# A change to a kernel

A Trainium2 kernel in raw Bass. Each change is traced through the code before it is run; then its result is given, and at the end why.

## The inputs

From the reference program:

~~~python
kernel_name = 'mk_vit_tower_d1_tok_img1024_r4_b8f14a'
~~~

The reference program's inputs, by name, type and shape:

~~~text
x: float32 [64, 3, 64, 64]
L0_tok_W: float32 [256, 768]
L0_tok_b: float32 [256]
L0_tok_pos_emb: float32 [16, 256]
L0_attn_W_DQ: float32 [128, 16]
L0_attn_W_UQ: float32 [16, 128]
L0_attn_W_DKV: float32 [256, 16]
L0_attn_W_UKV: float32 [32, 256]
L0_attn_W_QR: float32 [64, 16]
L0_attn_W_KR: float32 [64, 16]
L0_attn_W_O: float32 [16, 16]
L0_attn_q_norm_w: float32 [16]
L0_attn_k_norm_w: float32 [16]
L0_ffn_W1: float32 [4, 256, 1024]
L0_ffn_b1: float32 [4, 1024]
L0_ffn_W2: float32 [4, 1024, 256]
L0_ffn_b2: float32 [4, 256]
L0_ffn_Wu: float32 [256, 1]
L0_ffn_bu: float32 [1]
~~~

## The kernel

This version passes the check below. Parts that the changes do not touch are left out, as marked.

~~~python
from contextlib import ExitStack
import numpy as np
import concourse.bass as bass
from concourse import mybir
F32 = mybir.dt.float32
F32R = mybir.dt.float32r
ALU = mybir.AluOpType
ACT = mybir.ActivationFunctionType
AXX = mybir.AxisListType.X
P = 128
D = 256
NC_ = D // P
H, HD = 16, 16
HC = P // HD
T = 16
IMGS = 64
TOK = IMGS * T
GROUPS = TOK // P
GI = P // T
HALF_GROUPS = GROUPS // 2
HT = TOK // 2
KF = 768 // P
E = 4
FF = 1024
FC = FF // P
CLS = 4
LN_EPS = 1e-5
RMS_EPS = 1.1920929e-07
SCALE = HD ** -0.5
MASKED = -1e30
LN3 = float(np.log(3.0))
THRESH = [None, -LN3, 0.0, LN3]
XR = 3
UNITS = [(0, 0), (1, 0), (0, 1), (1, 1), (2, 0), (2, 1), (3, 0), (3, 1)]
STAGES = 8
STEPS = STAGES * HALF_GROUPS
SETUP = {}
# ... lines 38 to 42 left out
SETUP_W = _at
KEEP = {}
_at = 0
for _n, _w in (("pos", 256), ("wq", 256), ("wu", 256), ("b1", 32), ("bu", 1), ("ident", 128),
               ("block", HC), ("causal", T)):
    KEEP[_n] = (_at, _at + _w)
    _at += _w
KEEP_W = _at
def build(nc, x, wtok, setup, keep, w1, w2, b2, out, h2s, ws):
    with ExitStack() as ctx:
        def sb(name, shape, dt=F32):
            return ctx.enter_context(nc.sbuf_tensor(name, shape, dt))
        def sem(name):
            return ctx.enter_context(nc.semaphore(name))
        keep_sb = sb("keep_sb", [P, KEEP_W])
# ... lines 58 to 60 left out
        wbd = sb("wbd", [P, 4, P])
        u_sb = sb("u_sb", [P, 2, P])
        wqk = sb("wqk", [P, D])
# ... lines 64 to 75 left out
        hres = sb("hres", [P, 4, D])
        normed = sb("normed", [P, 4, D])
        kbuf = sb("kbuf", [P, 4, D])
        tbuf = sb("tbuf", [P, 4, 2, P])
        qkt = sb("qkt", [P, 4, 4, P])
        vx = sb("vx", [P, 4, H, HD + 1])
        bd = sb("bd", [P, 2, 2, HC, P])
        sq = bd[:, :, 0, :, :].rearrange("p r h t -> p r (h t)")[:, :, 0:2 * D].rearrange("p r (c f) -> p r c f", c=2)
        bnst = sb("bnst", [P, 4, 6])
        mv = sb("mv", [P, 2 * GROUPS, 2])
        ve = sb("ve", [P, 2 * GROUPS])
        rstd = sb("rstd", [P, 2 * GROUPS])
        neghalf = sb("neghalf", [P, 2 * H])
        ssq = sb("ssq", [P, 4, 2 * H])
        rinv = sb("rinv", [P, 4, 2 * H])
        mx = sb("mx", [P, 4, 2 * GI])
        rsum = sb("rsum", [P, 4, H])
        zr = sb("zr", [P, GROUPS])
# ... lines 94 to 96 left out
        wmix = sb("wmix", [P, GROUPS, 4])
        def kp(name):
            a, b = KEEP[name]
            return keep_sb[:, a:b]
        def st(name, rows=P):
            a, b = SETUP[name]
            return raw[0:rows, a:b]
        bank = [ctx.enter_context(nc.psum_tensor(f"bank{i}", [P, 512], F32)) for i in range(8)]
        projb = bank
        ld_keep, ld_setup, ld_wtok, ld_b2 = sem("ld_keep"), sem("ld_setup"), sem("ld_wtok"), sem("ld_b2")
# ... lines 107 to 112 left out
        setup_pe, setup_u, setup_done, ones_ready = sem("setup_pe"), sem("setup_u"), sem("setup_done"), sem("ones_ready")
        patch_done, hnt_done, proj_done, qkt_done = sem("patch_done"), sem("hnt_done"), sem("proj_done"), sem("qkt_done")
        score_done, pt_done, ctx_done, x2t_done = sem("score_done"), sem("pt_done"), sem("ctx_done"), sem("x2t_done")
        stats_ready, hn_ready, hnt_ready = sem("stats_ready"), sem("hn_ready"), sem("hnt_ready")
        sq_ready, v_ready, ssq_ready, rinv_ready = sem("sq_ready"), sem("v_ready"), sem("ssq_ready"), sem("rinv_ready")
        qk_ready, qkt_ready = sem("qk_ready"), sem("qkt_ready")
        qbd0_ready, qbd1_ready = sem("qbd0_ready"), sem("qbd1_ready")
        s_ready, p_ready, pt_ready = sem("s_ready"), sem("p_ready"), sem("pt_ready")
        pbd0_ready, pbd1_ready = sem("pbd0_ready"), sem("pbd1_ready")
        stats2_ready, x2_ready = sem("stats2_ready"), sem("x2_ready")
# ... lines 123 to 128 left out
        def wslots(m):
            s = (m // 2) % 2
            hi, lo = ((w2h, w2l) if m % 2 else (w1h, w1l))
            return (hi[s][:, :, :].rearrange("p a b -> p (a b)"), lo[s][:, :, :].rearrange("p a b -> p (a b)"))
        EARLY = {8 + i: (i // 4, i % 4) for i in range(16)}
# ... lines 134 to 145 left out
        def qbd(g, c):
            o = bd[:, g % 2, c, :, :].rearrange("p b (h q) -> p b h q", h=HC)
            a = qkt[:, g % 4, c, :].rearrange("p (b q) -> p b q", b=GI).unsqueeze(2).to_broadcast([P, GI, HC, T])
            m = kp("block").unsqueeze(1).unsqueeze(3).to_broadcast([P, GI, HC, T])
            return o, a, m
        def pbd(g, c):
            o = bd[:, g % 2, c, :, :].rearrange("p h (b q) -> p h b q", b=GI)
            a = tbuf[:, g % 4, c, :].rearrange("p (h q) -> p h q", h=HC).unsqueeze(2).to_broadcast([P, HC, GI, T])
            m = kp("block").unsqueeze(1).unsqueeze(3).to_broadcast([P, HC, GI, T])
            return o, a, m
        def wait_bd_free(eng, s, g):
            gg = g % 4
            if s == 3:
                if gg >= 2:
                    eng.wait_ge(score_done, g - 1)
                elif g >= 4:
                    eng.wait_ge(ctx_done, g - 1)
            elif gg < 2:
                eng.wait_ge(score_done, g + 3)
            else:
                eng.wait_ge(ctx_done, g - 1)
        block = ctx.enter_context(nc.Block())
        @block.sync
        def _(sp):
            def load_x(g):
                if g >= XR:
                    sp.wait_ge(patch_done, g - XR + 1)
                sp.dma_start(xt[:, g % XR, :, :], x[g]).then_inc(ld_x[g % XR], 16)
            def load_raw(m):
                if m == 0:
                    sp.wait_ge(setup_done, 1)
                else:
                    sp.wait_ge(wl_ready, 4 * m)
                e = m // 2
                if m % 2 == 0:
                    sp.dma_start(raw[:, :].rearrange("p (c f) -> p c f", c=NC_),
                                 w1[e].rearrange("(c p) f -> p c f", p=P)).then_inc(ld_raw, 16)
                else:
                    sp.dma_start(raw[:, :].rearrange("p (c f) -> p c f", c=FC),
                                 w2[e].rearrange("(c p) f -> p c f", p=P)).then_inc(ld_raw, 16)
            def load_acc(hf):
                for gg in range(4):
                    sp.wait_ge(st_h2[gg], 16 * (hf + 1))
                sp.wait_ge(st_w, 16 * (hf + 1))
                rows = h2s[hf * HT:(hf + 1) * HT, :].rearrange("(b j i) d -> j b i d", j=CLS, i=4)
                wrows = ws[hf * HT:(hf + 1) * HT, :].rearrange("(b j i) d -> j b i d", j=CLS, i=4)
                for j in range(CLS):
                    sp.dma_start(acc[:, hf * CLS + j, :], rows[j]).then_inc(ld_acc[hf], 16)
                    sp.dma_start(wcls[:, hf * CLS + j, :], wrows[j]).then_inc(ld_acc[hf], 16)
            sp.dma_start(keep_sb[:, :], keep).then_inc(ld_keep, 16)
            sp.dma_start(raw[:, 0:SETUP_W], setup).then_inc(ld_setup, 16)
            load_x(0)
# ... lines 198 to 207 left out
            load_x(6)
            load_raw(3)
# ... lines 210 to 222 left out
        def _(pe):
            ident = kp("ident")
            def mm(o, a, b, first, last, group=True):
                return pe.matmul(o, a, b, start=first, stop=last, skip_group_check=not group)
            def setup_products():
                pe.wait_ge(ld_keep, 16)
                pe.wait_ge(ld_setup, 16)
                for c in range(2):
                    r = mm(bank[5][:, c * P:(c + 1) * P], st("wuv", HD)[:, c * P:(c + 1) * P], st("wo", HD), True, True)
# ... lines 232 to 235 left out
                mm(bank[4][:, 2 * P:3 * P], st("wkr", 64), st("wqr", 64), True, True)
                pe.wait_ge(setup_u, 1)
                for c in range(2):
                    r = mm(bank[4][:, 3 * P:4 * P], st("wdkv")[:, c * P:(c + 1) * P], u_sb[:, c, :], c == 0, c == 1)
                r.then_inc(setup_pe, 1)
            def step(s, g):
                gg, base = g % 4, g - g % 4
                if s == 0:
                    pe.wait_ge(ld_x[g % XR], 16 * (g // XR + 1))
                    if g == 0:
                        pe.wait_ge(ld_wtok, 16)
                    if g >= 4:
                        pe.wait_ge(x2tl_ready, g - 3)
                    for c in range(KF):
                        r = mm(bank[gg][:, 0:D], xt[:, g % XR, c, :], wtok_sb[:, c, :], c == 0, c == KF - 1)
                    r.then_inc(patch_done, 1)
                elif s == 1:
                    pe.wait_ge(hn_ready, g + 1)
                    for c in range(NC_):
                        r = pe.transpose(bank[gg][:, c * P:(c + 1) * P], normed[:, gg, c * P:(c + 1) * P], ident)
                    r.then_inc(hnt_done, 1)
                elif s == 2:
                    if g == 0:
                        pe.wait_ge(setup_done, 1)
                    pe.wait_ge(hnt_ready, base + 2 * (gg % 2) + 2 if gg < 2 else g + 1)
                    if gg >= 2:
                        pe.wait_ge(qk_ready, g - 1)
                    for c in range(NC_):
                        r = mm(bank[2 * (g % 2) + c][:, :], tbuf[:, gg, c, :],
                               wbd[:, :, :].rearrange("p a b -> p (a b)"), True, True)
                    r.then_inc(proj_done, 1)
                elif s == 3:
                    pe.wait_ge(qk_ready, base + 3 + gg // 2)
                    for c in range(NC_):
                        pe.transpose(bank[gg][:, c * P:(c + 1) * P], normed[:, gg, c * P:(c + 1) * P], ident)
                    for c in range(NC_):
                        r = pe.transpose(bank[gg][:, (2 + c) * P:(3 + c) * P], kbuf[:, gg, c * P:(c + 1) * P], ident)
                    r.then_inc(qkt_done, 1)
                elif s == 4:
                    pe.wait_ge(qbd0_ready, g + 1)
                    pe.wait_ge(qbd1_ready, g + 1)
                    for c in range(NC_):
                        for b in range(GI):
                            o = (c * GI + b) * T
                            r = mm(bank[gg][:, o:o + T], bd[:, g % 2, c, b, :],
                                   qkt[:, gg, 2 + c, b * T:(b + 1) * T], True, True)
                    r.then_inc(score_done, 1)
                elif s == 5:
                    pe.wait_ge(p_ready, g + 1)
                    for c in range(NC_):
                        r = pe.transpose(bank[gg][:, c * P:(c + 1) * P], kbuf[:, gg, c * P:(c + 1) * P], ident)
                    r.then_inc(pt_done, 1)
                elif s == 6:
                    pe.wait_ge(pbd0_ready, g + 1)
                    pe.wait_ge(pbd1_ready, g + 1)
                    for h in range(H):
                        r = mm(bank[gg][:, h * (HD + 1):(h + 1) * (HD + 1)], bd[:, g % 2, h // HC, h % HC, :],
                               vx[:, gg, h, :], True, True)
                    r.then_inc(ctx_done, 1)
                else:
                    pe.wait_ge(x2_ready, g + 1)
                    for c in range(NC_):
                        r = pe.transpose(bank[gg][:, c * P:(c + 1) * P], normed[:, gg, c * P:(c + 1) * P], ident)
                    r.then_inc(x2t_done, 1)
            def layer1(n, fc):
                e, hf = UNITS[n]
                k = n * FC + fc
                if fc == 0:
                    pe.wait_ge(wl_ready, 4 * (2 * e + 1))
                    pe.wait_ge(x2tl_ready, 4 * (hf + 1))
                if k >= 2:
                    pe.wait_ge(hid_ready, k - 1)
                f = slice(fc * P, (fc + 1) * P)
                ps = bank[4 + k % 2]
# ... lines 310 to 314 left out
            def layer2(n, fc):
                e, hf = UNITS[n]
                if fc == 0:
                    pe.wait_ge(wl_ready, 4 * (2 * e + 2))
                    if n:
                        pe.wait_ge(acc_ready, 2 * n)
                pe.wait_ge(hidl_ready, n * FC + fc + 1)
                for j in range(CLS):
                    t = slice(j * P, (j + 1) * P)
# ... lines 324 to 341 left out
        def _(act):
            def step(s, g):
                gg = g % 4
                if s == 1:
                    act.wait_ge(hnt_done, g + 1)
                    act.activation(tbuf[:, gg, :, :], bank[gg][:, 0:D].rearrange("p (a b) -> p a b", a=2),
                                   ACT.Copy).then_inc(hnt_ready, 1)
                elif s == 2:
                    act.wait_ge(proj_done, g + 1)
                    if g >= 2:
                        act.wait_ge(ssq_ready, g - 1)
                    for c in range(NC_):
                        r = act.activation(sq[:, g % 2, c, :], bank[2 * (g % 2) + c][:, 0:2 * P], ACT.Square)
                    r.then_inc(sq_ready, 1)
                    if g == 0:
                        act.wait_ge(ones_ready, 1)
                    for c in range(NC_):
                        r = act.activation(vx[:, gg, c * HC:(c + 1) * HC, 0:HD],
                                           bank[2 * (g % 2) + c][:, 3 * P:4 * P].rearrange("p (h d) -> p h d", h=HC),
                                           ACT.Copy)
                    r.then_inc(v_ready, 1)
                elif s == 3:
                    act.wait_ge(qkt_done, g + 1)
                    act.activation(qkt[:, gg, :, :], bank[gg][:, :].rearrange("p (a b) -> p a b", a=4),
                                   ACT.Copy).then_inc(qkt_ready, 1)
                elif s == 4:
                    act.wait_ge(s_ready, g + 1)
                    act.activation(kbuf[:, gg, :], kbuf[:, gg, :], ACT.Exp).then_inc(p_ready, 1)
                elif s == 5:
                    act.wait_ge(pt_done, g + 1)
                    act.activation(tbuf[:, gg, :, :], bank[gg][:, 0:D].rearrange("p (a b) -> p a b", a=2),
                                   ACT.Copy).then_inc(pt_ready, 1)
                elif s == 6:
                    act.wait_ge(stats2_ready, g + 1)
                    act.dma_start(h2s[g * P:(g + 1) * P, :], hres[:, gg, :]).then_inc(st_h2[gg], 16)
                elif s == 7:
                    act.wait_ge(x2t_done, g + 1)
                    for c in range(NC_):
                        r = act.activation(
                            x2t_h[:, c, g // 4, :].rearrange("p (j g b i) -> p g b j i", j=CLS, g=4, i=4)[:, gg],
                            bank[gg][:, c * P:(c + 1) * P].rearrange("p (b j i) -> p b j i", j=CLS, i=4), ACT.Copy)
                    r.then_inc(x2th_ready, 1)
            def routing(hf):
                gs = slice(4 * hf, 4 * hf + 4)
                act.wait_ge(z_ready, hf + 1)
                act.activation(ez[:, gs], zt[:, gs], ACT.Exp, scale=-1.0).then_inc(ez_ready, 1)
                act.wait_ge(wmix_ready, hf + 1)
                act.dma_start(ws[hf * HT:(hf + 1) * HT, :].rearrange("(g p) i -> p g i", p=P),
                              wmix[:, gs, :]).then_inc(st_w, 16)
            def split_hi(m, quarter):
                act.wait_ge(ld_raw, 16 * (m + 1))
                wait_slot_free(act, m)
                f = slice(quarter * 512, (quarter + 1) * 512)
                act.activation(wslots(m)[0][:, f], raw[:, f], ACT.Copy).then_inc(wh_ready, 1)
            def hidden(n, fc):
                e, _ = UNITS[n]
                k = n * FC + fc
                act.wait_ge(l1_done, k + 1)
                if k >= 2:
                    act.wait_ge(hidl_ready, k - 1)
                b1 = kp("b1")[:, e * FC + fc:e * FC + fc + 1]
                act.activation(hid_h[:, fc, :], bank[4 + k % 2][:, :], ACT.Relu, bias=b1)
                act.activation(hid[:, k % 2, :], bank[4 + k % 2][:, :], ACT.Relu, bias=b1).then_inc(hid_ready, 1)
            for q in range(STEPS):
                step(q // 4, q % 4)
# ... lines 407 to 420 left out
        def _(pool):
            chained = [0]
            def link(ins):
                chained[0] += 1
                ins.then_inc(pool_chain, 1)
                pool.wait_ge(pool_chain, chained[0])
            def rsqrt(o, a, w):
                return pool.tensor_tensor(o, a, neghalf[:, 0:w], ALU.pow)
            def normalise(g, at, ready):
                gg = g % 4
                link(rsqrt(rstd[:, at:at + 1], ve[:, at:at + 1], 1))
                pool.tensor_scalar(normed[:, gg, :], hres[:, gg, :], mv[:, at, 0:1], rstd[:, at:at + 1],
                                   ALU.subtract, ALU.mult).then_inc(ready, 1)
            def spread(g, src, ready):
                pool.tensor_tensor(*src(g, 1), ALU.mult).then_inc(ready, 1)
            def step(s, g):
                gg = g % 4
                if s == 0:
                    pool.wait_ge(stats_ready, g + 1)
                    normalise(g, g, hn_ready)
                elif s == 2:
                    pool.wait_ge(ssq_ready, g + 1)
                    rsqrt(rinv[:, gg, :], ssq[:, gg, :], 2 * H).then_inc(rinv_ready, 1)
                elif s == 3:
                    pool.wait_ge(qkt_ready, g + 1)
                    wait_bd_free(pool, s, g)
                    spread(g, qbd, qbd1_ready)
                elif s == 5:
                    pool.wait_ge(pt_ready, g + 1)
                    wait_bd_free(pool, s, g)
                    spread(g, pbd, pbd1_ready)
                elif s == 6:
                    pool.wait_ge(stats2_ready, g + 1)
                    normalise(g, GROUPS + g, x2_ready)
            def split_lo(m, quarter):
                pool.wait_ge(wh_ready, 4 * m + quarter + 1)
                hi, lo = wslots(m)
                f = slice(quarter * 512, (quarter + 1) * 512)
                pool.tensor_tensor(lo[:, f], raw[:, f], hi[:, f].bitcast(F32), ALU.subtract).then_inc(wl_ready, 1)
            pool.memset(neghalf[:, :], -0.5).then_inc(ones_ready, 1)
            link(pool.memset(vx[:, :, :, :].rearrange("p a b c -> p (a b c)"), 1.0))
# ... lines 462 to 472 left out
        def _(dve):
            chained = [0]
            def link(ins):
                chained[0] += 1
                ins.then_inc(dve_chain, 1)
                dve.wait_ge(dve_chain, chained[0])
            def setup_weights():
                dve.wait_ge(setup_pe, 1)
                dve.tensor_copy(u_sb[:, :, :].rearrange("p a b -> p (a b)"), bank[5][:, 0:2 * P]).then_inc(setup_u, 1)
                dve.wait_ge(ld_keep, 16)
                link(dve.tensor_tensor(kp("pos"), kp("pos"), st("bias"), ALU.add))
                link(dve.tensor_tensor(wqk[:, :], kp("wq"), st("wk"), ALU.mult))
# ... lines 485 to 488 left out
                dve.tensor_tensor(wbd[:, 2, :], wbd[:, 2, :], kp("wq")[:, 0:P], ALU.mult).then_inc(setup_done, 1)
            def stats(gg, at):
                link(dve.bn_stats(bnst[:, gg, :], hres[:, gg, :]))
                link(dve.bn_aggr(mv[:, at, :], bnst[:, gg, :]))
                return dve.tensor_scalar(ve[:, at:at + 1], mv[:, at, 1:2], LN_EPS, None, ALU.add)
            def heads(ap):
                return ap.rearrange("p (h d) -> p h d", d=HD)
            def norm_qk(g):
                gg = g % 4
                dve.wait_ge(rinv_ready, g + 1)
                dve.wait_ge(v_ready, g + 1)
                for c in range(NC_):
                    ps = bank[2 * (g % 2) + c]
                    f = slice(c * P, (c + 1) * P)
                    r0 = 2 * HC * c
                    rb = rinv[:, gg, r0:r0 + 2 * HC].unsqueeze(2).to_broadcast([P, 2 * HC, HD])
                    dve.tensor_tensor(heads(normed[:, gg, f]), heads(ps[:, 0:P]), rb[:, 0:HC], ALU.mult)
                    r = dve.tensor_tensor(heads(kbuf[:, gg, f]), heads(ps[:, P:2 * P]), rb[:, HC:2 * HC], ALU.mult)
                link(r)
                link(dve.tensor_tensor(kbuf[:, gg, :], kbuf[:, gg, :], wqk[:, :], ALU.mult))
                for c in range(NC_):
                    f = slice(c * P, (c + 1) * P)
                    r = dve.tensor_tensor(kbuf[:, gg, f], kbuf[:, gg, f], bank[2 * (g % 2) + c][:, 2 * P:3 * P], ALU.add)
                r.then_inc(qk_ready, 1)
            def step(s, g):
                gg = g % 4
                if s == 0:
                    dve.wait_ge(patch_done, g + 1)
                    if g >= 4:
                        dve.wait_ge(st_h2[gg], 16)
                    link(dve.tensor_tensor(hres[:, gg, :], bank[gg][:, 0:D], kp("pos"), ALU.add))
                    stats(gg, g).then_inc(stats_ready, 1)
                elif s == 2:
                    dve.wait_ge(sq_ready, g + 1)
                    link(dve.tensor_reduce(ssq[:, gg, :], sq[:, g % 2, :, :].rearrange("p c (h d) -> p (c h) d", d=HD),
                                           AXX, ALU.add))
                    dve.tensor_scalar(ssq[:, gg, :], ssq[:, gg, :], 1.0 / HD, RMS_EPS, ALU.mult,
                                      ALU.add).then_inc(ssq_ready, 1)
                    if gg:
                        norm_qk(g - 1)
                    if gg == 3:
                        norm_qk(g)
                elif s == 3:
                    dve.wait_ge(qkt_ready, g + 1)
                    wait_bd_free(dve, s, g)
                    dve.tensor_tensor(*qbd(g, 0), ALU.mult).then_inc(qbd0_ready, 1)
                elif s == 4:
                    dve.wait_ge(score_done, g + 1)
                    sc = kbuf[:, gg, :].rearrange("p (a k) -> p a k", k=T)
                    link(dve.scalar_tensor_tensor(sc, bank[gg][:, 0:D].rearrange("p (a k) -> p a k", k=T), SCALE,
                                                  kp("causal").unsqueeze(1).to_broadcast([P, 2 * GI, T]),
                                                  ALU.mult, ALU.add))
                    link(dve.tensor_reduce(mx[:, gg, :], sc, AXX, ALU.max))
                    dve.tensor_tensor(sc, sc, mx[:, gg, :].unsqueeze(2).to_broadcast([P, 2 * GI, T]),
                                      ALU.subtract).then_inc(s_ready, 1)
                elif s == 5:
                    dve.wait_ge(pt_ready, g + 1)
                    wait_bd_free(dve, s, g)
                    dve.tensor_tensor(*pbd(g, 0), ALU.mult).then_inc(pbd0_ready, 1)
                elif s == 6:
                    dve.wait_ge(ctx_done, g + 1)
                    cx = bank[gg][:, 0:H * (HD + 1)].rearrange("p (h d) -> p h d", d=HD + 1)
                    link(dve.reciprocal(rsum[:, gg, :], cx[:, :, HD]))
                    link(dve.tensor_tensor(heads(kbuf[:, gg, :]), cx[:, :, 0:HD],
                                           rsum[:, gg, :].unsqueeze(2).to_broadcast([P, H, HD]), ALU.mult))
                    link(dve.tensor_tensor(hres[:, gg, :], hres[:, gg, :], kbuf[:, gg, :], ALU.add))
                    at = GROUPS + g
                    stats(gg, at).then_inc(stats2_ready, 1)
                    link(dve.scalar_tensor_tensor(kbuf[:, gg, :], hres[:, gg, :], mv[:, at, 0:1], kp("wu"),
                                                  ALU.subtract, ALU.mult, accum_out=zr[:, g:g + 1]))
                elif s == 7:
                    dve.wait_ge(x2th_ready, g + 1)
                    for c in range(NC_):
                        def cols(t):
                            return t[:, c, g // 4, :].rearrange("p (j g b i) -> p g b j i", j=CLS, g=4, i=4)[:, gg]
                        r = dve.tensor_tensor(cols(x2t_l), bank[gg][:, c * P:(c + 1) * P].rearrange(
                            "p (b j i) -> p b j i", j=CLS, i=4), cols(x2t_h).bitcast(F32), ALU.subtract)
                    r.then_inc(x2tl_ready, 1)
            def routing(hf):
                gs = slice(4 * hf, 4 * hf + 4)
                dve.wait_ge(x2_ready, 4 * (hf + 1))
                link(dve.tensor_tensor(zt[:, gs], zr[:, gs], rstd[:, GROUPS + 4 * hf:GROUPS + 4 * hf + 4], ALU.mult))
                dve.tensor_scalar(zt[:, gs], zt[:, gs], kp("bu"), None, ALU.add).then_inc(z_ready, 1)
                dve.wait_ge(ez_ready, hf + 1)
                link(dve.tensor_scalar(uu[:, gs], ez[:, gs], 1.0, None, ALU.add))
# ... lines 574 to 580 left out
            def hidden_lo(n, fc):
                k = n * FC + fc
                dve.wait_ge(hid_ready, k + 1)
                dve.tensor_tensor(hid_l[:, fc, :], hid[:, k % 2, :], hid_h[:, fc, :].bitcast(F32),
                                  ALU.subtract).then_inc(hidl_ready, 1)
            def mix(n):
                e, hf = UNITS[n]
                def w(j):
                    i = (e - j) % 4
                    return wcls[:, hf * CLS + j, i:i + 1]
# ... lines 591 to 623 left out
def kernel(**inputs):
# ... lines 625 to 631 left out
    at = {k[len("L0_attn_"):]: v for k, v in a.items() if k.startswith("L0_attn_")}
    def chunks(w):
        return w.reshape(2, P, -1).transpose(1, 0, 2).reshape(P, -1)
    def rows(v):
        return np.broadcast_to(v.reshape(1, -1), (P, v.size))
    f32 = np.float32
    setup = np.zeros((P, SETUP_W), f32)
    keep = np.zeros((P, KEEP_W), f32)
    def put(t, where, name, v):
        s = where[name][0]
        t[:v.shape[0], s:s + v.shape[1]] = v
    put(setup, SETUP, "wdq", np.tile(at["W_DQ"], (1, HC)))
    put(setup, SETUP, "wuq", np.tile(at["W_UQ"].T, (1, HC)))
    put(setup, SETUP, "wdkv", chunks(np.tile(at["W_DKV"], (1, HC))))
    put(setup, SETUP, "wuk", chunks(np.tile(at["W_UKV"][:HD].T, (1, HC))))
    put(setup, SETUP, "wkr", np.tile(at["W_KR"], (1, HC)))
    put(setup, SETUP, "wqr", np.tile(at["W_QR"], (1, HC)))
    put(setup, SETUP, "wuv", at["W_UKV"][HD:])
    put(setup, SETUP, "wo", np.tile(at["W_O"].T, (1, HC)))
    put(setup, SETUP, "wk", rows(np.tile(at["k_norm_w"], H)))
    put(setup, SETUP, "bias", rows(a["L0_tok_b"]))
    pos = a["L0_tok_pos_emb"].reshape(4, 4, D).transpose(1, 0, 2).reshape(T, D)
    put(keep, KEEP, "pos", np.tile(pos, (GI, 1)))
    put(keep, KEEP, "wq", rows(np.tile(at["q_norm_w"], H)))
# ... lines 656 to 668 left out
    aps = [nc.dram_tensor(n, v.shape, mybir.dt.from_np(v.dtype), kind="ExternalInput").ap() for n, v in arrays.items()]
    out = nc.dram_tensor("out", (IMGS, T, D), F32, kind="ExternalOutput").ap()
    h2s = nc.dram_tensor("h2_rows", (TOK, D), F32, kind="Internal").ap()
    ws = nc.dram_tensor("mix_rows", (TOK, 4), F32, kind="Internal").ap()
# ... lines 673 to 676 left out
~~~

## The check

Each version is built for the chip and then run in the instruction-level simulator with its race detector on. The run must end, and the outputs must be finite and agree with the reference within bounds. A version can fail by a data race, a semaphore race, a deadlock, NaN or inf, wrong values, a read of memory that it has not written, or a refusal by the build. The simulator fills memory that was never written with NaN and refuses most reads of bytes that still belong to an earlier tile. The race detector takes semaphore waits and drains, with what follows from them, as order. Queue order serves between TensorE's matmuls and transposes, except in the row-tile case below; on another engine it does not order a compute instruction's write after an earlier compute instruction's read, whatever the distance. It also counts as data races, when nothing orders them, two engines on one PSUM bank and 32-partition quadrant, reads included; two matmuls from different row tiles of one tiling mode into one bank and quadrant; and two Pool instructions in which different Q7 cores both read or both write the same 16 partitions, the cores being counted from each operand's start partition. A wait on an engine's compute instruction covers its earlier compute instructions. Most reads of SBUF or PSUM bytes last written under another tensor's name are refused, padding included.

## Change 1, to the kernel above

~~~diff
--- before.py
+++ after.py
@@ -4,6 +4,8 @@
 from concourse import mybir
 F32 = mybir.dt.float32
 F32R = mybir.dt.float32r
+BF16 = mybir.dt.bfloat16
+FP16 = mybir.dt.float16
 ALU = mybir.AluOpType
 ACT = mybir.ActivationFunctionType
 AXX = mybir.AxisListType.X
@@ -29,8 +31,9 @@
 SCALE = HD ** -0.5
 MASKED = -1e30
 LN3 = float(np.log(3.0))
+PARTS = [(0, 0), (0, 1), (0, 2), (1, 0), (1, 1)]
 THRESH = [None, -LN3, 0.0, LN3]
-XR = 3
+XR = 2
 UNITS = [(0, 0), (1, 0), (0, 1), (1, 1), (2, 0), (2, 1), (3, 0), (3, 1)]
 STAGES = 8
 STEPS = STAGES * HALF_GROUPS
@@ -44,7 +47,7 @@
 KEEP = {}
 _at = 0
 for _n, _w in (("pos", 256), ("wq", 256), ("wu", 256), ("b1", 32), ("bu", 1), ("ident", 128),
-               ("block", HC), ("causal", T)):
+               ("block", HC), ("causal", T), ("eps", 2)):
     KEEP[_n] = (_at, _at + _w)
     _at += _w
 KEEP_W = _at
@@ -59,8 +62,6 @@
         xt = sb("xt", [P, XR, KF, P])
         wtok_sb = sb("wtok_sb", [P, KF, D])
         wbd = sb("wbd", [P, 4, P])
-        u_sb = sb("u_sb", [P, 2, P])
-        wqk = sb("wqk", [P, D])
         b2_sb = sb("b2_sb", [P, E, D])
         w1h = [sb(f"w1h{i}", [P, NC_, FF], F32R) for i in range(2)]
         w1l = [sb(f"w1l{i}", [P, NC_, FF], F32R) for i in range(2)]
@@ -77,15 +78,17 @@
         normed = sb("normed", [P, 4, D])
         kbuf = sb("kbuf", [P, 4, D])
         tbuf = sb("tbuf", [P, 4, 2, P])
-        qkt = sb("qkt", [P, 4, 4, P])
-        vx = sb("vx", [P, 4, H, HD + 1])
-        bd = sb("bd", [P, 2, 2, HC, P])
-        sq = bd[:, :, 0, :, :].rearrange("p r h t -> p r (h t)")[:, :, 0:2 * D].rearrange("p r (c f) -> p r c f", c=2)
+        u_sb = tbuf[:, 3, :, :]
+        wqk = keep_sb[:, KEEP["wq"][0]:KEEP["wq"][1]]
+        sp16 = sb("sp16", [P, 4, 2, 2, P], FP16)
+        kt3 = sb("kt3", [P, 4, 3, 2, P], BF16)
+        v3 = sb("v3", [P, 4, 3, H, HD + 1], BF16)
+        bd = sb("bd", [P, 2, 4, HC, P], FP16)
+        sq = bd[:, :, :, :, :].rearrange("p r a h t -> p r (a h t)").bitcast(F32)[:, :, 0:2 * D].rearrange(
+            "p r (c f) -> p r c f", c=2)
         bnst = sb("bnst", [P, 4, 6])
         mv = sb("mv", [P, 2 * GROUPS, 2])
-        ve = sb("ve", [P, 2 * GROUPS])
         rstd = sb("rstd", [P, 2 * GROUPS])
-        neghalf = sb("neghalf", [P, 2 * H])
         ssq = sb("ssq", [P, 4, 2 * H])
         rinv = sb("rinv", [P, 4, 2 * H])
         mx = sb("mx", [P, 4, 2 * GI])
@@ -101,8 +104,10 @@
         def st(name, rows=P):
             a, b = SETUP[name]
             return raw[0:rows, a:b]
-        bank = [ctx.enter_context(nc.psum_tensor(f"bank{i}", [P, 512], F32)) for i in range(8)]
-        projb = bank
+        psum = ctx.enter_context(nc.psum_tensor("psum", [P, 8, 512], F32))
+        bank = [psum[:, i, :] for i in range(8)]
+        def proj_banks(g):
+            return psum[:, 2 * (g % 2):2 * (g % 2) + 2, :]
         ld_keep, ld_setup, ld_wtok, ld_b2 = sem("ld_keep"), sem("ld_setup"), sem("ld_wtok"), sem("ld_b2")
         ld_x = [sem(f"ld_x{i}") for i in range(XR)]
         ld_raw = sem("ld_raw")
@@ -113,13 +118,13 @@
         setup_pe, setup_u, setup_done, ones_ready = sem("setup_pe"), sem("setup_u"), sem("setup_done"), sem("ones_ready")
         patch_done, hnt_done, proj_done, qkt_done = sem("patch_done"), sem("hnt_done"), sem("proj_done"), sem("qkt_done")
         score_done, pt_done, ctx_done, x2t_done = sem("score_done"), sem("pt_done"), sem("ctx_done"), sem("x2t_done")
-        stats_ready, hn_ready, hnt_ready = sem("stats_ready"), sem("hn_ready"), sem("hnt_ready")
-        sq_ready, v_ready, ssq_ready, rinv_ready = sem("sq_ready"), sem("v_ready"), sem("ssq_ready"), sem("rinv_ready")
-        qk_ready, qkt_ready = sem("qk_ready"), sem("qkt_ready")
-        qbd0_ready, qbd1_ready = sem("qbd0_ready"), sem("qbd1_ready")
-        s_ready, p_ready, pt_ready = sem("s_ready"), sem("p_ready"), sem("pt_ready")
-        pbd0_ready, pbd1_ready = sem("pbd0_ready"), sem("pbd1_ready")
-        stats2_ready, x2_ready = sem("stats2_ready"), sem("x2_ready")
+        stats_ready, std_ready, hn_ready, hnt_ready = sem("stats_ready"), sem("std_ready"), sem("hn_ready"), sem("hnt_ready")
+        sq_ready, va_ready, vrest_ready, v_ready = sem("sq_ready"), sem("va_ready"), sem("vrest_ready"), sem("v_ready")
+        ssq_ready, rms_ready, qk_ready = sem("ssq_ready"), sem("rms_ready"), sem("qk_ready")
+        qka_ready, krest_ready, k_ready = sem("qka_ready"), sem("krest_ready"), sem("k_ready")
+        qbd_ready, pbd_ready = sem("qbd_ready"), sem("pbd_ready")
+        s_ready, p_ready, pta_ready = sem("s_ready"), sem("p_ready"), sem("pta_ready")
+        stats2_ready, std2_ready, x2_ready = sem("stats2_ready"), sem("std2_ready"), sem("x2_ready")
         x2th_ready, x2tl_ready = sem("x2th_ready"), sem("x2tl_ready")
         z_ready, ez_ready, wmix_ready = sem("z_ready"), sem("ez_ready"), sem("wmix_ready")
         wh_ready, wl_ready = sem("wh_ready"), sem("wl_ready")
@@ -143,16 +148,6 @@
                     eng.wait_ge(l1_done, FC * (n + 1))
                 else:
                     eng.wait_ge(l2_done, 2 * (n + 1))
-        def qbd(g, c):
-            o = bd[:, g % 2, c, :, :].rearrange("p b (h q) -> p b h q", h=HC)
-            a = qkt[:, g % 4, c, :].rearrange("p (b q) -> p b q", b=GI).unsqueeze(2).to_broadcast([P, GI, HC, T])
-            m = kp("block").unsqueeze(1).unsqueeze(3).to_broadcast([P, GI, HC, T])
-            return o, a, m
-        def pbd(g, c):
-            o = bd[:, g % 2, c, :, :].rearrange("p h (b q) -> p h b q", b=GI)
-            a = tbuf[:, g % 4, c, :].rearrange("p (h q) -> p h q", h=HC).unsqueeze(2).to_broadcast([P, HC, GI, T])
-            m = kp("block").unsqueeze(1).unsqueeze(3).to_broadcast([P, HC, GI, T])
-            return o, a, m
         def wait_bd_free(eng, s, g):
             gg = g % 4
             if s == 3:
@@ -260,25 +255,28 @@
                     pe.wait_ge(hnt_ready, base + 2 * (gg % 2) + 2 if gg < 2 else g + 1)
                     if gg >= 2:
                         pe.wait_ge(qk_ready, g - 1)
+                        pe.wait_ge(vrest_ready, g - 1)
                     for c in range(NC_):
                         r = mm(bank[2 * (g % 2) + c][:, :], tbuf[:, gg, c, :],
                                wbd[:, :, :].rearrange("p a b -> p (a b)"), True, True)
                     r.then_inc(proj_done, 1)
                 elif s == 3:
                     pe.wait_ge(qk_ready, base + 3 + gg // 2)
+                    pe.wait_ge(vrest_ready, base + 3 + gg // 2)
                     for c in range(NC_):
                         pe.transpose(bank[gg][:, c * P:(c + 1) * P], normed[:, gg, c * P:(c + 1) * P], ident)
                     for c in range(NC_):
                         r = pe.transpose(bank[gg][:, (2 + c) * P:(3 + c) * P], kbuf[:, gg, c * P:(c + 1) * P], ident)
                     r.then_inc(qkt_done, 1)
                 elif s == 4:
-                    pe.wait_ge(qbd0_ready, g + 1)
-                    pe.wait_ge(qbd1_ready, g + 1)
+                    pe.wait_ge(qbd_ready, g + 1)
+                    pe.wait_ge(k_ready, g + 1)
                     for c in range(NC_):
                         for b in range(GI):
                             o = (c * GI + b) * T
-                            r = mm(bank[gg][:, o:o + T], bd[:, g % 2, c, b, :],
-                                   qkt[:, gg, 2 + c, b * T:(b + 1) * T], True, True)
+                            for n, (a, m) in enumerate(PARTS):
+                                r = mm(bank[gg][:, o:o + T], bd[:, g % 2, 2 * a + c, b, :],
+                                       kt3[:, gg, m, c, b * T:(b + 1) * T], n == 0, n == len(PARTS) - 1)
                     r.then_inc(score_done, 1)
                 elif s == 5:
                     pe.wait_ge(p_ready, g + 1)
@@ -286,11 +284,13 @@
                         r = pe.transpose(bank[gg][:, c * P:(c + 1) * P], kbuf[:, gg, c * P:(c + 1) * P], ident)
                     r.then_inc(pt_done, 1)
                 elif s == 6:
-                    pe.wait_ge(pbd0_ready, g + 1)
-                    pe.wait_ge(pbd1_ready, g + 1)
+                    pe.wait_ge(pbd_ready, g + 1)
+                    pe.wait_ge(v_ready, g + 1)
                     for h in range(H):
-                        r = mm(bank[gg][:, h * (HD + 1):(h + 1) * (HD + 1)], bd[:, g % 2, h // HC, h % HC, :],
-                               vx[:, gg, h, :], True, True)
+                        c, hc = h // HC, h % HC
+                        for n, (a, m) in enumerate(PARTS):
+                            r = mm(bank[gg][:, h * (HD + 1):(h + 1) * (HD + 1)], bd[:, g % 2, 2 * a + c, hc, :],
+                                   v3[:, gg, m, h, :], n == 0, n == len(PARTS) - 1)
                     r.then_inc(ctx_done, 1)
                 else:
                     pe.wait_ge(x2_ready, g + 1)
@@ -340,39 +340,46 @@
                     layer2(n, fc)
         @block.scalar
         def _(act):
+            def two(ap):
+                return ap.rearrange("p (a b) -> p a b", a=2)
+            def std(at, ready, wait):
+                act.wait_ge(*wait)
+                act.activation(rstd[:, at:at + 1], mv[:, at, 1:2], ACT.Sqrt, bias=kp("eps")[:, 0:1]).then_inc(ready, 1)
             def step(s, g):
                 gg = g % 4
-                if s == 1:
+                if s == 0:
+                    if g == 0:
+                        act.wait_ge(ld_keep, 16)
+                    std(g, std_ready, (stats_ready, g + 1))
+                elif s == 1:
                     act.wait_ge(hnt_done, g + 1)
-                    act.activation(tbuf[:, gg, :, :], bank[gg][:, 0:D].rearrange("p (a b) -> p a b", a=2),
-                                   ACT.Copy).then_inc(hnt_ready, 1)
+                    act.activation(tbuf[:, gg, :, :], two(bank[gg][:, 0:D]), ACT.Copy).then_inc(hnt_ready, 1)
                 elif s == 2:
                     act.wait_ge(proj_done, g + 1)
                     if g >= 2:
                         act.wait_ge(ssq_ready, g - 1)
-                    for c in range(NC_):
-                        r = act.activation(sq[:, g % 2, c, :], bank[2 * (g % 2) + c][:, 0:2 * P], ACT.Square)
-                    r.then_inc(sq_ready, 1)
+                    ps = proj_banks(g)
+                    act.activation(sq[:, g % 2, :, :], ps[:, :, 0:2 * P], ACT.Square).then_inc(sq_ready, 1)
                     if g == 0:
                         act.wait_ge(ones_ready, 1)
-                    for c in range(NC_):
-                        r = act.activation(vx[:, gg, c * HC:(c + 1) * HC, 0:HD],
-                                           bank[2 * (g % 2) + c][:, 3 * P:4 * P].rearrange("p (h d) -> p h d", h=HC),
-                                           ACT.Copy)
-                    r.then_inc(v_ready, 1)
+                    act.activation(v3[:, gg, 0, :, 0:HD].rearrange("p (c h) d -> p c h d", c=NC_),
+                                   ps[:, :, 3 * P:4 * P].rearrange("p c (h d) -> p c h d", h=HC),
+                                   ACT.Copy).then_inc(va_ready, 1)
+                    act.wait_ge(ssq_ready, g + 1)
+                    act.activation(rinv[:, gg, :], ssq[:, gg, :], ACT.Sqrt, scale=1.0 / HD,
+                                   bias=kp("eps")[:, 1:2]).then_inc(rms_ready, 1)
                 elif s == 3:
                     act.wait_ge(qkt_done, g + 1)
-                    act.activation(qkt[:, gg, :, :], bank[gg][:, :].rearrange("p (a b) -> p a b", a=4),
-                                   ACT.Copy).then_inc(qkt_ready, 1)
+                    act.activation(sp16[:, gg, 0, :, :], two(bank[gg][:, 0:D]), ACT.Copy)
+                    act.activation(kt3[:, gg, 0, :, :], two(bank[gg][:, D:2 * D]), ACT.Copy).then_inc(qka_ready, 1)
                 elif s == 4:
                     act.wait_ge(s_ready, g + 1)
                     act.activation(kbuf[:, gg, :], kbuf[:, gg, :], ACT.Exp).then_inc(p_ready, 1)
                 elif s == 5:
                     act.wait_ge(pt_done, g + 1)
-                    act.activation(tbuf[:, gg, :, :], bank[gg][:, 0:D].rearrange("p (a b) -> p a b", a=2),
-                                   ACT.Copy).then_inc(pt_ready, 1)
+                    act.activation(sp16[:, gg, 0, :, :], two(bank[gg][:, 0:D]), ACT.Copy).then_inc(pta_ready, 1)
                 elif s == 6:
-                    act.wait_ge(stats2_ready, g + 1)
+                    std(GROUPS + g, std2_ready, (stats2_ready, g + 1))
                     act.dma_start(h2s[g * P:(g + 1) * P, :], hres[:, gg, :]).then_inc(st_h2[gg], 16)
                 elif s == 7:
                     act.wait_ge(x2t_done, g + 1)
@@ -424,41 +431,25 @@
                 chained[0] += 1
                 ins.then_inc(pool_chain, 1)
                 pool.wait_ge(pool_chain, chained[0])
-            def rsqrt(o, a, w):
-                return pool.tensor_tensor(o, a, neghalf[:, 0:w], ALU.pow)
-            def normalise(g, at, ready):
-                gg = g % 4
-                link(rsqrt(rstd[:, at:at + 1], ve[:, at:at + 1], 1))
-                pool.tensor_scalar(normed[:, gg, :], hres[:, gg, :], mv[:, at, 0:1], rstd[:, at:at + 1],
-                                   ALU.subtract, ALU.mult).then_inc(ready, 1)
-            def spread(g, src, ready):
-                pool.tensor_tensor(*src(g, 1), ALU.mult).then_inc(ready, 1)
             def step(s, g):
                 gg = g % 4
-                if s == 0:
-                    pool.wait_ge(stats_ready, g + 1)
-                    normalise(g, g, hn_ready)
-                elif s == 2:
-                    pool.wait_ge(ssq_ready, g + 1)
-                    rsqrt(rinv[:, gg, :], ssq[:, gg, :], 2 * H).then_inc(rinv_ready, 1)
+                if s == 2:
+                    pool.wait_ge(vrest_ready, g + 1)
+                    rest = tbuf[:, gg, :, :].rearrange("p c (h d) -> p (c h) d", d=HD)
+                    link(pool.tensor_copy(v3[:, gg, 1, :, 0:HD], rest))
+                    pool.tensor_tensor(v3[:, gg, 2, :, 0:HD], rest, v3[:, gg, 1, :, 0:HD], ALU.subtract).then_inc(v_ready, 1)
                 elif s == 3:
-                    pool.wait_ge(qkt_ready, g + 1)
-                    wait_bd_free(pool, s, g)
-                    spread(g, qbd, qbd1_ready)
-                elif s == 5:
-                    pool.wait_ge(pt_ready, g + 1)
-                    wait_bd_free(pool, s, g)
-                    spread(g, pbd, pbd1_ready)
-                elif s == 6:
-                    pool.wait_ge(stats2_ready, g + 1)
-                    normalise(g, GROUPS + g, x2_ready)
+                    pool.wait_ge(krest_ready, g + 1)
+                    rest = kbuf[:, gg, :].rearrange("p (c t) -> p c t", c=NC_)
+                    link(pool.tensor_copy(kt3[:, gg, 1, :, :], rest))
+                    pool.tensor_tensor(kt3[:, gg, 2, :, :], rest, kt3[:, gg, 1, :, :], ALU.subtract).then_inc(k_ready, 1)
             def split_lo(m, quarter):
                 pool.wait_ge(wh_ready, 4 * m + quarter + 1)
                 hi, lo = wslots(m)
                 f = slice(quarter * 512, (quarter + 1) * 512)
                 pool.tensor_tensor(lo[:, f], raw[:, f], hi[:, f].bitcast(F32), ALU.subtract).then_inc(wl_ready, 1)
-            pool.memset(neghalf[:, :], -0.5).then_inc(ones_ready, 1)
-            link(pool.memset(vx[:, :, :, :].rearrange("p a b c -> p (a b c)"), 1.0))
+            link(pool.memset(v3[:, :, :, :, :].rearrange("p a b h d -> p (a b h d)"), 0.0))
+            pool.memset(v3[:, :, 0, :, HD:HD + 1], 1.0).then_inc(ones_ready, 1)
             for q in range(STEPS):
                 step(q // 4, q % 4)
                 if q in EARLY:
@@ -478,38 +469,57 @@
                 dve.wait_ge(dve_chain, chained[0])
             def setup_weights():
                 dve.wait_ge(setup_pe, 1)
-                dve.tensor_copy(u_sb[:, :, :].rearrange("p a b -> p (a b)"), bank[5][:, 0:2 * P]).then_inc(setup_u, 1)
+                dve.tensor_copy(u_sb, bank[5][:, 0:2 * P].rearrange("p (a b) -> p a b", a=2)).then_inc(setup_u, 1)
                 dve.wait_ge(ld_keep, 16)
                 link(dve.tensor_tensor(kp("pos"), kp("pos"), st("bias"), ALU.add))
-                link(dve.tensor_tensor(wqk[:, :], kp("wq"), st("wk"), ALU.mult))
                 dve.wait_ge(setup_pe, 2)
                 link(dve.tensor_tensor(wbd[:, :, :].rearrange("p n (h d) -> p n h d", h=HC),
                                        bank[4][:, :].rearrange("p (n h d) -> p n h d", n=4, h=HC),
                                        kp("block").unsqueeze(1).unsqueeze(3).to_broadcast([P, 4, HC, HD]), ALU.mult))
-                dve.tensor_tensor(wbd[:, 2, :], wbd[:, 2, :], kp("wq")[:, 0:P], ALU.mult).then_inc(setup_done, 1)
+                link(dve.tensor_tensor(wbd[:, 2, :], wbd[:, 2, :], kp("wq")[:, 0:P], ALU.mult))
+                dve.tensor_tensor(wqk, kp("wq"), st("wk"), ALU.mult).then_inc(setup_done, 1)
             def stats(gg, at):
                 link(dve.bn_stats(bnst[:, gg, :], hres[:, gg, :]))
-                link(dve.bn_aggr(mv[:, at, :], bnst[:, gg, :]))
-                return dve.tensor_scalar(ve[:, at:at + 1], mv[:, at, 1:2], LN_EPS, None, ALU.add)
+                return dve.bn_aggr(mv[:, at, :], bnst[:, gg, :])
+            def normalise(g, at, std, ready):
+                gg = g % 4
+                dve.wait_ge(std, g + 1)
+                link(dve.reciprocal(rstd[:, at:at + 1], rstd[:, at:at + 1]))
+                dve.tensor_scalar(normed[:, gg, :], hres[:, gg, :], mv[:, at, 0:1], rstd[:, at:at + 1],
+                                  ALU.subtract, ALU.mult).then_inc(ready, 1)
+            def late(g, last_step):
+                if g % 4:
+                    last_step(g - 1)
+                if g % 4 == 3:
+                    last_step(g)
+            def spread_queries(g):
+                a = sp16[:, g % 4, :, :, :].rearrange("p s c (b q) -> p (s c) b q", q=T)
+                for h in range(HC):
+                    r = dve.tensor_scalar(bd[:, g % 2, :, :, h * T:(h + 1) * T], a, kp("block")[:, h:h + 1], None, ALU.mult)
+                r.then_inc(qbd_ready, 1)
+            def spread_probabilities(g):
+                a = sp16[:, g % 4, :, :, :].rearrange("p s c (h q) -> p (s c) h q", q=T)
+                for b in range(GI):
+                    r = dve.tensor_scalar(bd[:, g % 2, :, :, b * T:(b + 1) * T], a, kp("block")[:, b:b + 1], None, ALU.mult)
+                r.then_inc(pbd_ready, 1)
             def heads(ap):
                 return ap.rearrange("p (h d) -> p h d", d=HD)
+            def chunked_heads(ap):
+                return ap.rearrange("p c (h d) -> p c h d", d=HD)
             def norm_qk(g):
                 gg = g % 4
-                dve.wait_ge(rinv_ready, g + 1)
-                dve.wait_ge(v_ready, g + 1)
-                for c in range(NC_):
-                    ps = bank[2 * (g % 2) + c]
-                    f = slice(c * P, (c + 1) * P)
-                    r0 = 2 * HC * c
-                    rb = rinv[:, gg, r0:r0 + 2 * HC].unsqueeze(2).to_broadcast([P, 2 * HC, HD])
-                    dve.tensor_tensor(heads(normed[:, gg, f]), heads(ps[:, 0:P]), rb[:, 0:HC], ALU.mult)
-                    r = dve.tensor_tensor(heads(kbuf[:, gg, f]), heads(ps[:, P:2 * P]), rb[:, HC:2 * HC], ALU.mult)
-                link(r)
-                link(dve.tensor_tensor(kbuf[:, gg, :], kbuf[:, gg, :], wqk[:, :], ALU.mult))
-                for c in range(NC_):
-                    f = slice(c * P, (c + 1) * P)
-                    r = dve.tensor_tensor(kbuf[:, gg, f], kbuf[:, gg, f], bank[2 * (g % 2) + c][:, 2 * P:3 * P], ALU.add)
-                r.then_inc(qk_ready, 1)
+                ps = proj_banks(g)
+                dve.wait_ge(rms_ready, g + 1)
+                link(dve.reciprocal(rinv[:, gg, :], rinv[:, gg, :]))
+                rb = rinv[:, gg, :].rearrange("p (c a h) -> p c a h", c=NC_, a=2).unsqueeze(4).to_broadcast(
+                    [P, NC_, 2, HC, HD])
+                qn = normed[:, gg, :].rearrange("p (c h d) -> p c h d", c=NC_, d=HD)
+                kn = kbuf[:, gg, :].rearrange("p (c h d) -> p c h d", c=NC_, d=HD)
+                kn2 = kbuf[:, gg, :].rearrange("p (c f) -> p c f", c=NC_)
+                link(dve.tensor_tensor(kn, chunked_heads(ps[:, :, P:2 * P]), rb[:, :, 1], ALU.mult))
+                dve.tensor_tensor(qn, chunked_heads(ps[:, :, 0:P]), rb[:, :, 0], ALU.mult)
+                link(dve.tensor_tensor(kbuf[:, gg, :], kbuf[:, gg, :], wqk, ALU.mult))
+                dve.tensor_tensor(kn2, kn2, ps[:, :, 2 * P:3 * P], ALU.add).then_inc(qk_ready, 1)
             def step(s, g):
                 gg = g % 4
                 if s == 0:
@@ -518,20 +528,24 @@
                         dve.wait_ge(st_h2[gg], 16)
                     link(dve.tensor_tensor(hres[:, gg, :], bank[gg][:, 0:D], kp("pos"), ALU.add))
                     stats(gg, g).then_inc(stats_ready, 1)
+                    late(g, lambda n: normalise(n, n, std_ready, hn_ready))
                 elif s == 2:
                     dve.wait_ge(sq_ready, g + 1)
-                    link(dve.tensor_reduce(ssq[:, gg, :], sq[:, g % 2, :, :].rearrange("p c (h d) -> p (c h) d", d=HD),
-                                           AXX, ALU.add))
-                    dve.tensor_scalar(ssq[:, gg, :], ssq[:, gg, :], 1.0 / HD, RMS_EPS, ALU.mult,
-                                      ALU.add).then_inc(ssq_ready, 1)
-                    if gg:
-                        norm_qk(g - 1)
-                    if gg == 3:
-                        norm_qk(g)
+                    dve.tensor_reduce(ssq[:, gg, :], sq[:, g % 2, :, :].rearrange("p c (h d) -> p (c h) d", d=HD),
+                                      AXX, ALU.add).then_inc(ssq_ready, 1)
+                    dve.wait_ge(va_ready, g + 1)
+                    dve.tensor_tensor(chunked_heads(tbuf[:, gg, :, :]), chunked_heads(proj_banks(g)[:, :, 3 * P:4 * P]),
+                                      v3[:, gg, 0, :, 0:HD].rearrange("p (c h) d -> p c h d", c=NC_),
+                                      ALU.subtract).then_inc(vrest_ready, 1)
+                    late(g, norm_qk)
                 elif s == 3:
-                    dve.wait_ge(qkt_ready, g + 1)
+                    dve.wait_ge(qka_ready, g + 1)
+                    b2v = bank[gg][:, :].rearrange("p (n c t) -> p n c t", n=2, c=NC_)
+                    dve.tensor_tensor(kbuf[:, gg, :].rearrange("p (c t) -> p c t", c=NC_), b2v[:, 1], kt3[:, gg, 0, :, :],
+                                      ALU.subtract).then_inc(krest_ready, 1)
+                    link(dve.tensor_tensor(sp16[:, gg, 1, :, :], b2v[:, 0], sp16[:, gg, 0, :, :], ALU.subtract))
                     wait_bd_free(dve, s, g)
-                    dve.tensor_tensor(*qbd(g, 0), ALU.mult).then_inc(qbd0_ready, 1)
+                    spread_queries(g)
                 elif s == 4:
                     dve.wait_ge(score_done, g + 1)
                     sc = kbuf[:, gg, :].rearrange("p (a k) -> p a k", k=T)
@@ -542,9 +556,11 @@
                     dve.tensor_tensor(sc, sc, mx[:, gg, :].unsqueeze(2).to_broadcast([P, 2 * GI, T]),
                                       ALU.subtract).then_inc(s_ready, 1)
                 elif s == 5:
-                    dve.wait_ge(pt_ready, g + 1)
+                    dve.wait_ge(pta_ready, g + 1)
+                    link(dve.tensor_tensor(sp16[:, gg, 1, :, :], bank[gg][:, 0:D].rearrange("p (c t) -> p c t", c=NC_),
+                                           sp16[:, gg, 0, :, :], ALU.subtract))
                     wait_bd_free(dve, s, g)
-                    dve.tensor_tensor(*pbd(g, 0), ALU.mult).then_inc(pbd0_ready, 1)
+                    spread_probabilities(g)
                 elif s == 6:
                     dve.wait_ge(ctx_done, g + 1)
                     cx = bank[gg][:, 0:H * (HD + 1)].rearrange("p (h d) -> p h d", d=HD + 1)
@@ -553,9 +569,12 @@
                                            rsum[:, gg, :].unsqueeze(2).to_broadcast([P, H, HD]), ALU.mult))
                     link(dve.tensor_tensor(hres[:, gg, :], hres[:, gg, :], kbuf[:, gg, :], ALU.add))
                     at = GROUPS + g
-                    stats(gg, at).then_inc(stats2_ready, 1)
-                    link(dve.scalar_tensor_tensor(kbuf[:, gg, :], hres[:, gg, :], mv[:, at, 0:1], kp("wu"),
-                                                  ALU.subtract, ALU.mult, accum_out=zr[:, g:g + 1]))
+                    r = stats(gg, at)
+                    r.then_inc(stats2_ready, 1)
+                    dve.wait_ge(stats2_ready, g + 1)
+                    dve.scalar_tensor_tensor(kbuf[:, gg, :], hres[:, gg, :], mv[:, at, 0:1], kp("wu"),
+                                             ALU.subtract, ALU.mult, accum_out=zr[:, g:g + 1])
+                    late(g, lambda n: normalise(n, GROUPS + n, std2_ready, x2_ready))
                 elif s == 7:
                     dve.wait_ge(x2th_ready, g + 1)
                     for c in range(NC_):
@@ -650,6 +669,7 @@
     put(setup, SETUP, "wo", np.tile(at["W_O"].T, (1, HC)))
     put(setup, SETUP, "wk", rows(np.tile(at["k_norm_w"], H)))
     put(setup, SETUP, "bias", rows(a["L0_tok_b"]))
+    put(keep, KEEP, "eps", np.broadcast_to(np.array([LN_EPS, RMS_EPS], f32), (P, 2)))
     pos = a["L0_tok_pos_emb"].reshape(4, 4, D).transpose(1, 0, 2).reshape(T, D)
     put(keep, KEEP, "pos", np.tile(pos, (GI, 1)))
     put(keep, KEEP, "wq", rows(np.tile(at["q_norm_w"], H)))
~~~

### Trace

1. Hunks.
- Constants: BF16, FP16, `PARTS`, `XR` 3→2, keep gains "eps".
- Buffers: `u_sb` aliases `tbuf[:, 3]`, `wqk` aliases keep "wq"; new `sp16`, `kt3`, `v3`; `bd` becomes FP16 [P,2,4,8,128]; `sq` is its F32 bitcast; `ve`, `neghalf` removed.
- PSUM: one tensor [P,8,512]; `proj_banks(g)` = banks 2(g%2), 2(g%2)+1.
- Semaphores renamed; `qbd`/`pbd` removed.
- PE: s2/s3 wait `vrest_ready`; s4/s6 run five accumulating 16-bit matmuls.
- ACT: Sqrt in s0/s2/s6; two-bank reads in s2; 16-bit copies in s3/s5.
- Pool: splits v and k residuals; new memsets.
- DVE: setup reordered, `normalise`, spreads, new `norm_qk`, s2/s3/s5/s6.
- Host: "eps".

The driver loops are partly left out. The printed `step(q // 4, q % 4)` gives stage-major order within a half.

2. Projection banks in s2: can two engines read one bank at once? PE writes g=0,2 into banks 0,1 and g=1,3 into banks 2,3. The Trainium skill ("PSUM — Partial Sum Buffer") states that two engines on one bank and quadrant collide even when both only read.
- ACT queue: Square(g) → `sq_ready`, Copy(g) → `va_ready`, wait `ssq_ready ≥ g+1`, Sqrt(g) → `rms_ready`.
- DVE vrest(g) reads `proj_banks(g)` after `dve.wait_ge(va_ready, g + 1)`, which covers Square(g) and Copy(g).
- `norm_qk(n)` waits `rms_ready ≥ n+1`, later still on ACT.
- g=2: ACT Square(2) on banks 0,1 waits `proj_done ≥ 3`; PE s2(2) waited `qk_ready ≥ 1` and `vrest_ready ≥ 1`, so DVE reads for g=0 are complete.
- g=3: `qk_ready ≥ 2`, `vrest_ready ≥ 2` cover g=1 on banks 2,3.
- While DVE reads banks 2,3 (vrest(1)) or banks 0,1 (norm_qk(0)), ACT's next bank read is g=2, held behind `qk_ready ≥ 1`, and it touches 0,1 only.
- PE s3(g=0) writes bank 0 after `qk_ready ≥ 3`, covering norm_qk(2); s3(g=2) writes bank 2 after `qk_ready ≥ 4`. Second half: base 4 gives 7 and 8.
No overlap remains.

3. Does s2 deadlock? DVE s2(1): reduce(1), vrest(1), norm_qk(0) needs `rms_ready ≥ 1`, given after `ssq_ready ≥ 1`. PE s2(2) needs `qk_ready ≥ 1`, produced in DVE s2(1), which needs only `sq_ready ≥ 2`, `va_ready ≥ 2`. ACT reaches Square(1) after `ssq_ready ≥ 1`. DVE s2(3) runs norm_qk(2), norm_qk(3); ACT Sqrt(3) needs only reduce(3). Every wait has an earlier producer.

4. s0/s1 with `late`. DVE: stats(0); stats(1), normalise(0); stats(2), normalise(1); stats(3), normalise(2), normalise(3). ACT std(g) waits `stats_ready ≥ g+1`. PE s1(0) writes bank 0 after `hn_ready ≥ 1`, which follows the DVE read of bank 0. The reciprocal on `rstd` waits `std ≥ g+1` and is linked. `eps` is read after `act.wait_ge(ld_keep, 16)`. `normed` write at g=4: `patch_done ≥ 5` follows PE's wait `x2tl_ready ≥ 1`, hence the s7 transposes of g=0. Ordered throughout.

5. `tbuf`. vrest(g) overwrites `tbuf[:, gg]`, read by PE s2(g): `va_ready` follows `proj_done ≥ g+1`. Pool reads it after `vrest_ready ≥ g+1`. ACT s1(g+4) rewrites it: PE s6(g) waited `v_ready ≥ g+1` and precedes `hnt_done` for g+4. The old s5 write to `tbuf` is gone. Alias `u_sb = tbuf[:, 3]`: same tensor name, written by the setup copy, read by PE after `setup_u ≥ 1`. ACT s1(3) overwrites it after `hnt_done ≥ 4`; that covers the setup matmul if `setup_products` precedes PE s1(3). The call site is left out. With `setup_weights` on DVE before its s0(3) normalise, `setup_pe ≥ 2` also covers it; that placement is unprinted too.

6. `kbuf` and `kt3`. DVE s3 writes `kbuf[:, gg]` after `qka_ready ≥ g+1`, which follows `qkt_done`, the PE transposes that read it. Pool reads it after `krest_ready`; DVE s4 overwrites it after `score_done ≥ g+1`, and PE s4 waited `k_ready ≥ g+1`. PE s4 writes bank gg after `qbd_ready`, later on DVE than both bank reads. `norm_qk(g)` writing `kbuf` after the unlinked s6(g−4) instruction: links in later DVE steps wait on later instructions, which covers it. `x2_ready` likewise covers `zr` for `routing`.

7. `sp16`. ACT s5(g) writes slot [gg,0] after `pt_done`, which follows `p_ready`, `s_ready`, hence spread_queries(g). ACT s3(g+4) follows `qkt_done`, behind PE s6(g) and `pbd_ready`. The DVE residual write is linked before each spread.

8. `bd` and `sq`. One row r holds 4·8·128 = 4096 FP16 = 2048 F32; `sq` takes the first 512 F32 of it, under the name `bd`. ACT Square(g≥2) waits `ssq_ready ≥ g−1`; for g=4, `proj_done` follows PE s6(2) in queue order. spread_queries(0) overwrites row 0, read by reduce(2): links in norm_qk and s3 lie between. `wait_bd_free`: s3 g=2 waits `score_done ≥ 1`; s5 g=0 waits 3, g=1 waits 4, g=2 `ctx_done ≥ 1`. Of DVE's s3 steps PE s4(0) needs only s3(0), for `qbd_ready` and, through Pool's `k_ready`, for `krest_ready`, so no cycle. The eight spread writes are disjoint and fill all of row r.

9. `v3` first writes. The full zero memset is linked, then the ones column increments `ones_ready`; ACT waits it at g=0. Parts 1 and 2 keep a zero denominator column, so the sum column is p0·1 + p1·1 from PARTS (0,0) and (1,0). ACT rewrite at g+4 follows `proj_done`, behind PE s6(g).

10. Layouts. `bd[r, 2a+c, b, h·16+q]` from `sp16` "(s c) b q" matches the old `qbd` with index 2a+c; the probability spread matches `pbd`. `rinv` "(c a h)" equals the old r0 = 16c, q first. `Sqrt(ssq/16 + RMS_EPS)` then reciprocal equals the old pow −0.5. `wbd[:, 2]` uses "wq" before the in-place product, with a link between. norm_qk reads `wqk` behind later links and `setup_done`.

11. Accumulation. Each group of five has start on n=0 and finishes before the next begins, so the next start clears only bits of finished groups, and data stays. Precision: q, p carry about 22 bits, k, v about 24; the dropped (1,2) term is about 2⁻²⁷. ACT Sqrt error is at most 58 ULP as measured in [1,2).

12. Legality. Matmuls pair an FP16 stationary operand with a BF16 moving one; the Trainium skill does not say whether that mix is allowed, so it stays open. Two-bank ACT/DVE reads: the Trainium skill ("SBUF — State Buffer") reports a 2 KiB later step landing in the next bank, and here it lies inside one tensor row. Each DVE instruction has one PSUM input; Pool has none. `rb[:, :, 1]` is 4-D.

13. Space. Removed: xt slot 3072, u_sb 1024, wqk 1024, qkt 8192, vx 4352, ve and neghalf 192 = 17856 B. Added: sp16 4096, kt3 6144, v3 6528, eps 8 = 16776 B; `bd` stays 16384 B. Net shrink.

14. `XR = 2`. load_x(g) waits `patch_done ≥ g−1`; PE waits `16·(g//2+1)`. load_x(2), (3) need only s0(0), s0(1). load_x(4) needs s0(2). The interleaving with `load_raw` is left out.

15. Weighing. No certain fault appears in the printed lines. Open: the FP16×BF16 matmul at build, then the `u_sb` alias and SP order. The riskiest new access is DVE vrest reading the projection banks beside ACT, closed by `dve.wait_ge(va_ready, g + 1)` and PE's `vrest_ready` waits. The forecast is a pass.

Verdict before the run: it passes the check (chance of passing: 62 in 100).

### Result

The version deadlocked.

~~~text
DeadlockException: Deadlock detected!
simulate(): machine quiescent with 27 timeline(s) still parked — deadlock:
  core 0 I-3066: parked on SemWait { wait: SyncWait { sync_type: semaphore, id: 106, ant_name: Some("ld_raw"), wait_mode: sem_ge_imm, wait_value: Some(64), wait_reg: None }, receive_overhead_ns: 8 }
  core 0 I-3567: parked on SemWait { wait: SyncWait { sync_type: semaphore, id: 154, ant_name: Some("wh_ready"), wait_mode: sem_ge_imm, wait_value: Some(13), wait_reg: None }, receive_overhead_ns: 35 }
[cut]
~~~

## Trying a fix

Two parked waits name the fourth weight: `split_hi(3, 0)` waits `ld_raw` ≥ 16·(3+1) = 64, and `split_lo(3, 0)` waits `wh_ready` ≥ 4·3+0+1 = 13, behind it. `EARLY` puts this split at step 20, stage 5 of the first half. SP issues `load_raw(3)` only after `load_x(6)`, which waits `patch_done` ≥ 6−XR+1. `XR = 3` made that 4, met by the first half; `XR = 2` makes it 5. The fifth increment comes from PE stage 0 of g=4, which waits `x2tl_ready` ≥ 1, from stage 7, behind ACT's blocked step. The cycle closes. A repair can issue `load_raw(3)` without a second-half patch. Swapping the two printed SP lines does so; returning to three x slots would undo the space saving. Among printed places only this load stands behind `load_x(6)`.

~~~diff
--- before.py
+++ after.py
@@ -201,6 +201,6 @@
             load_raw(2)
             load_x(5)
+            load_raw(3)
             load_x(6)
-            load_raw(3)
             load_acc(0)
             load_x(7)
~~~

`load_raw(3)` then waits only `wl_ready` ≥ 12, given by the splits of steps 8 to 19. `load_x(6)` waits `patch_done` ≥ 5 and is needed by PE two groups later; `load_x(5)` needs only 4. No buffer or semaphore count changes. The risks are the left-out SP lines, where `load_x(7)` likely stands and now needs `patch_done` ≥ 6, and faults in stages 6, 7 and the second half that the deadlock hid. A pass is likelier. Chance of passing: 80 in 100.

The patched version passed the check.

The pass confirms that the new SP order ends the deadlock and that nothing in stages 6 and 7 or the second half fails the check; the patched version was not run on a chip. It cures the fault and gives up no printed part of the change: `XR = 2` stays. The patch's context lines print `load_acc(0)` and then `load_x(7)` after `load_x(6)`. So the place of `load_x(7)` is not left out there, and `load_raw(3)` was not the only printed load behind `load_x(6)`. The later SP lines remain unprinted. Setting `XR` back to 3 would mend the wait too, for 3072 B per partition.

## Why change 1 failed

The rule: a wait on a sequencer holds everything issued behind it. The Trainium skill ("DMA: Bandwidth & Descriptors") states that a DMA's semaphore wait happens on the issuing sequencer before dispatch. Before the change, the four patch steps of the first half were enough for `load_x(6)`; that protected the order of the two SP lines. A chip would hang on the same cycle (not run).

The trace in hindsight. Step 14 went wrong. It followed the changed wait only to g=4 ("load_x(4) needs s0(2)") and closed with "The interleaving with `load_raw` is left out." That is false for the deciding pair: `load_x(6)` followed by `load_raw(3)` is printed. The step never asked which half supplies the count that `load_x(6)` awaits, although `pe.wait_ge(x2tl_ready, g - 3)` and the `EARLY` table are printed too.

Step 15 listed "SP order" last among the open points without testing it. Its "No certain fault appears in the printed lines" and its forecast of a pass fall with step 14.

The byte sums of step 13 recount correctly (17856 and 16776). The FP16 with BF16 matmul and the `u_sb` alias stand in the patched version too, so neither caused the failure; its pass settles nothing about the chip.

To carry over. When a ring of load buffers shrinks, recompute the slot-free wait for every load up to the last. For each one, check whether anything issued behind it on the same sequencer is needed to produce the awaited count.
